# A change to a kernel

A Trainium2 kernel in Tile. Each change is traced through the code before it is run; then its result is given, and at the end why.

## The inputs

From the reference program:

~~~python
kernel_name = 'mk_seq_preln_d4_jaxref_r8_f74b08'
~~~

The reference program's inputs, by name, type and shape:

~~~text
L0_attn_hidden_states: float32 [8, 512, 128]
L0_attn_Wq: float32 [128, 128]
L0_attn_bq: float32 [128]
L0_attn_Wk: float32 [128, 128]
L0_attn_bk: float32 [128]
L0_attn_Wv: float32 [128, 128]
L0_attn_bv: float32 [128]
L0_attn_Wo: float32 [128, 128]
L0_attn_bo: float32 [128]
L0_ffn_w_gate: float32 [352, 128]
L0_ffn_w_up: float32 [352, 128]
L0_ffn_w_down: float32 [128, 352]
L1_attn_Wq: float32 [128, 128]
L1_attn_Aq: float32 [128, 8]
L1_attn_Bq: float32 [8, 128]
L1_attn_Wk: float32 [128, 128]
L1_attn_Ak: float32 [128, 8]
L1_attn_Bk: float32 [8, 128]
L1_attn_Wv: float32 [128, 128]
L1_attn_Av: float32 [128, 8]
L1_attn_Bv: float32 [8, 128]
L1_attn_Wp: float32 [128, 128]
L1_ffn_w1_w: float32 [512, 128]
L1_ffn_w1_s: float32 [512]
L1_ffn_w2_w: float32 [512, 128]
L1_ffn_w2_s: float32 [512]
L1_ffn_h1_w: float32 [512, 512]
L1_ffn_h1_s: float32 [512]
L1_ffn_h2_w: float32 [512, 512]
L1_ffn_h2_s: float32 [512]
L1_ffn_w3_w: float32 [128, 512]
L1_ffn_w3_s: float32 [128]
L2_attn_W_qkv: float32 [384, 128]
L2_ffn_W_r: float32 [128, 128]
L2_ffn_W_k: float32 [128, 128]
L2_ffn_W_v: float32 [128, 128]
L2_ffn_mu_r: float32 [128]
L2_ffn_mu_k: float32 [128]
L3_attn_W_in: float32 [512, 128]
L3_attn_conv_w: float32 [256, 1, 4]
L3_attn_conv_b: float32 [256]
L3_attn_W_x: float32 [32, 256]
L3_attn_B_log: float32 [256, 16]
L3_attn_W_out: float32 [128, 256]
L3_attn_ln_g: float32 [128]
L3_attn_ln_b: float32 [128]
L3_ffn_W_Q: float32 [128, 128]
L3_ffn_W_K: float32 [128, 128]
L3_ffn_W_O: float32 [128, 128]
L3_ffn_W_inv: float32 [128, 128]
L3_ffn_V_fwd: float32 [8, 128, 64]
L3_ffn_W_fwd: float32 [8, 128, 64]
L3_ffn_U_fwd: float32 [8, 128, 64]
L3_ffn_b_fwd: float32 [8, 128]
L3_ffn_V_inv: float32 [8, 128, 64]
L3_ffn_W_inv_exp: float32 [8, 128, 64]
L3_ffn_U_inv: float32 [8, 128, 64]
L3_ffn_b_inv: float32 [8, 128]
L3_ffn_router_w1: float32 [128, 128]
L3_ffn_router_b1: float32 [128]
L3_ffn_router_w2: float32 [8, 128]
L3_ffn_router_b2: float32 [8]
L3_ffn_alpha_bi: float32 []
L3_ffn_expert_bias: float32 [8]
~~~

## The kernel

This version passes the check below. Parts that the changes do not touch are left out, as marked.

~~~python
import math
from contextlib import ExitStack
import concourse.bass as bass
import concourse.tile as tile
from concourse import mybir
from concourse._compat import with_exitstack
from concourse.masks import make_causal_mask, make_identity
F32 = mybir.dt.float32
BF16 = mybir.dt.bfloat16
U32 = mybir.dt.uint32
F32R = mybir.dt.float32r
ENG = mybir.EngineType
ENGINES = {ENG.PE, ENG.Activation, ENG.DVE, ENG.Pool, ENG.SP}
# ... lines 14 to 16 left out
PSUM = bass.MemoryType.PSUM
P = 128
B, T, D = 8, 512, 128
NT = T // P
NH, DH = 16, 8
NG = 4
BIG = 1.0e30
MROW = 31
CROW = 8
R1, R2 = 62, 64
# ... lines 27 to 38 stand in the diff
BACKLOG, AHEAD = 0.0, 0.3
LAP, PASS = 1, 1
HELD = {}
PE, ACT, DVE, POOL, SP = "PE", "ACT", "DVE", "POOL", "SP"
def _free(ap):
    n = 1
    for k in ap.shape[1:]:
        n *= k
    return n
class Engine:
    def __init__(self, plan, key, engine):
        self._plan, self._key, self._engine = plan, key, engine
# ... lines 51 to 56 left out
class Pieces:
    def __init__(self, plan, tiles):
        self.plan, self.free, self.seen = plan, list(tiles), None
    def ready(self, n):
        if len(self.free) < n:
            return None
        if self.seen is None:
            self.seen = sorted(self.plan.idle(t) for t in self.free)
        return self.seen[n - 1] if n else 0.0
    def take(self):
        t = min(self.free, key=self.plan.idle)
        self.free.remove(t)
        return t
    def give(self, *ts):
        self.free.extend(ts)
class Plan:
    TABLES = {AF.Exp: "exp", AF.Tanh: "exp", AF.Gelu: "gelu"}
    def __init__(self):
        self.t = {k: 0.0 for k in (PE, ACT, DVE, POOL, SP)}
        self.dma, self.table = 0.0, None
        self.landed = [0.0] * 8
        self.tiles, self.others = {}, {}
        self.pools = {}
        self.streams, self.done = [], set()
        self.began, self.tiling, self.group = 0.0, (P, P), [None, 0.0, 0]
        self.loads, self.work, self.warm, self.filler = {}, [], [], None
    def keys(self, ap):
        return [ap.name]
    def idle(self, ap):
        return max(max(self.tiles.get(k, (0.0, 0.0))) for k in self.keys(ap))
    def written(self, ap):
        return max(self.tiles.get(k, (0.0, 0.0))[0] for k in self.keys(ap))
    def cost(self, key, op, out, ins):
        n = _free(out)
        bank = any(a.name.startswith("bank") for a in ins)
# ... lines 92 to 118 left out
    def enter(self, key, op, args, kw):
# ... lines 120 to 151 left out
        for a in aps + [out]:
            for k in self.keys(a):
                for d in (False, True):
                    if not (dma if d else key == PE):
                        self.others[k, d] = max(self.others.get((k, d), 0.0), end)
        for a in aps:
            for k in self.keys(a):
                w, r = self.tiles.get(k, (0.0, 0.0))
                self.tiles[k] = (w, max(r, end))
        for k in self.keys(out) + ([] if also is None else self.keys(also)):
            w, r = self.tiles.get(k, (0.0, 0.0))
            self.tiles[k] = (max(w, end), r)
    def array(self, op, ready, n, lhsT):
        rows, cols = (P, P) if lhsT is None else (lhsT.shape[0], _free(lhsT))
        full = lhsT is not None and lhsT.dtype == F32
        tiling = (P if rows > 64 else 64, P if cols > 64 else 64 if cols > 32 else 32)
        key = (n, full, tiling)
        if key == self.group[0] and self.group[2] < P * P // (tiling[0] * tiling[1]):
            begin = max(self.group[1], ready + LOAD)
            self.group[2] += 1
        else:
            begin = self.earliest(ready, tiling)
            begin = max(self.t[PE], self.fill_wait(begin, ready, tiling))
            self.group = [key if tiling != (P, P) else None, begin, 1]
        slow = self.slow(begin)
        if lhsT is None:
            time, work = 0.109, 0.109
        else:
            time = n * CYCLE * (4 if full else 1)
            work = time * min(rows, P) / P * min(cols, P) / P
            if full:
                time = max(time, 0.223 if tiling[1] == P else 0.11)
        self.began, self.tiling = begin, tiling
        self.t[PE] = max(self.t[PE], begin + time * slow)
        self.worked(begin, work)
        return begin + time * slow + 0.165 + 0.05
    def earliest(self, ready, tiling):
        slow = self.slow(self.t[PE])
        free = self.began if tiling == self.tiling else self.t[PE] + DRAIN * slow
        return max(self.t[PE], max(ready, free) + LOAD * slow)
    def slow(self, t):
        k = int(t / WINDOW)
        while len(self.warm) <= k:
            self.warm.append(self.loads.get(len(self.warm) - 1, 0.0) >= BUSY * WINDOW)
        return 1 if self.warm[k] else 2
    def worked(self, t, work):
        k = int(t / WINDOW)
# ... lines 199 to 218 stand in the diff
        kind = name.rstrip("0123456789_")
        n = int("".join(c for c in name[len(kind) :].split("_")[0] if c.isdigit()) or 0)
        if kind in ("shift", "values"):
            kind += str(ORDER[n // 2] // B)
            n = 0
        held = HELD.get(kind, 0.0) + OLDER * (n if kind in ("quant", "f", "tern", "mix", "ssm", "out") else 0)
        self.streams.append([name, held, gen, set(after), None])
    def begins(self, s):
        key, tiles, counts, when, tiling, then = s[4]
        if when is not None and not when():
# ... lines 229 to 232 left out
        for what, n in counts.items():
            if what == "spare":
                r = 0.0 if len(self.pools["slot"].free) >= (n() if callable(n) else n) else None
            else:
                r = self.pools[what].ready(n)
            if r is None:
                return None
            t = max(t, r)
        if key == PE:
            t = self.earliest(t, tiling)
            late = max(0.0, min(self.t[k] for k in then) - t - AHEAD) if then else 0.0
            return t + (0.0 if tiling == self.tiling else CHANGE) + BACKLOG * late + s[1]
        return max(t, self.t[key]) + OTHER + s[1]
    def run(self):
        while self.streams:
            new = next((s for s in self.streams if s[4] is None and s[3] <= self.done), None)
            if new is None:
                for p in self.pools.values():
                    p.seen = None
                ready = [(self.begins(s), i, s) for i, s in enumerate(self.streams) if s[4] is not None]
                ready = [r for r in ready if r[0] is not None]
                assert ready, [(s[0], s[4] and (s[4][0], s[4][2]), s[3] - self.done) for s in self.streams]
                new = min(ready)[2]
            self.cur = new[0]
            try:
                new[4] = next(new[2])
            except StopIteration:
                self.streams.remove(new)
                self.done.add(new[0])
def need(key, *tiles, when=None, tiling=(P, P), then=(), **counts):
    return key, tiles, counts, when, tiling, then
@with_exitstack
def tile_transformer(ctx: ExitStack, tc: tile.TileContext, d: dict, out: bass.AP, layout: dict):
    plan = Plan()
    pe, act, dve = Engine(plan, PE, tc.nc.tensor), Engine(plan, ACT, tc.nc.scalar), Engine(plan, DVE, tc.nc.vector)
    pool, sp = Engine(plan, POOL, tc.nc.gpsimd), Engine(plan, SP, tc.nc.sync)
    fixed = ctx.enter_context(tc.tile_pool(name="fixed", bufs=1))
    small = ctx.enter_context(tc.tile_pool(name="small", bufs=6))
    psum = ctx.enter_context(tc.tile_pool(name="psum", bufs=1, space=PSUM))
    dram = ctx.enter_context(tc.tile_pool(name="dram", bufs=1, space=bass.MemoryType.DRAM))
    ctx.enter_context(tc.manual_schedule(engines=ENGINES))
    def const(shape, name, dtype=F32):
        return fixed.tile(shape, dtype, name=name, tag=name)
    slots = plan.pools["slot"] = Pieces(plan, [const([P, T], f"s{i}") for i in range(N_SLOTS)])
    banks = plan.pools["bank"] = Pieces(plan, [psum.tile([P, 512], F32, tag=f"bank{i}", name=f"bank{i}_") for i in range(8)])
# ... lines 278 to 296 stand in the diff
    def first_of(what, b, n, younger):
        return lambda: n if all(f"{what}{i}" in plan.done for i in range(b)) else younger
    rws = plan.pools["rw"] = Pieces(plan, [const([P, T], f"rw{i}", F32R) for i in range(2)])
    shared = const([P, T], "shared", F32R)
    bb = const([64, P], "bb", F32R)
    def parts(ap, n):
        return ap.rearrange("p (n c) -> p n c", n=n)
    x_in = d["x"].rearrange("(b t p) d -> b p t d", b=B, p=P)
    x_out = out.rearrange("(b t p) d -> b p t d", b=B, p=P)
    xs = [const([P, NT, D], f"x{b}") for b in range(B)]
    tabs = {}
    def source(pack, field):
        off, n = layout[pack][field]
        return d[pack][:, off : off + n]
    def load(engine, dst, pack, *fields):
        off = layout[pack][fields[0]][0]
        end = sum(layout[pack][fields[-1]])
        rows = d[pack].shape[0]
        engine.dma_start(out=dst[0:rows, 0 : end - off], in_=d[pack][:, off:end])
        for f in fields:
            o, n = layout[pack][f]
            tabs[pack, f] = dst[0:rows, o - off : o - off + n]
    def w(pack, field):
        return tabs[pack, field]
    def row(field):
        off, n = layout["rows"][field]
# ... lines 323 to 325 left out
    sp.dma_start(out=xs[0], in_=x_in[0])
    wa = slots.take()
    load(act, wa, "l0a", "WqT", "WkT", "WvT", "WoT")
    fresh = [slots.take() for _ in range(2)]
    for engine, t, n in ((sp, fresh[0], "qconst"), (act, fresh[1], "kconst")):
        dve.memset(t, 0.0)
        for j in range(2):
            engine.dma_start(out=t[64 * j + 32 : 64 * j + 48], in_=source("l0a", n)[CROW : CROW + 16])
    for j in range(2):
        sp.dma_start(
            out=fresh[1][64 * j + R1 : 64 * j + R1 + 2],
            in_=source("l0a", "kconst").rearrange("(m r) t -> m r t", r=32)[2 * j : 2 * j + 2, MROW],
        )
    n_rows = d["rows"].shape[0]
    rows_t = const([P, n_rows], "rows")
# ... lines 341 to 344 left out
    def moments(src, name, eps=1e-5):
# ... lines 346 to 350 left out
        ve = small.tile([P, NT], F32, tag="ve", name=f"ve_{name}")
        pool.tensor_scalar(ve, mv[:, :, 1], eps, None, ALU.add)
        rstd = small.tile([P, NT], F32, tag="rstd", name=f"rstd_{name}")
        pool.tensor_tensor(rstd, ve, nhalf, ALU.pow)
        return mv, rstd
    def normalized(src, nm, engine, spare=0):
        yield need(DVE, src, slot=1, spare=spare)
        xn = slots.take()
        mv, rstd = moments(src, nm)
        yield need(POOL if engine is pool else DVE, rstd)
        for t in range(NT):
            engine.tensor_scalar(
                parts(xn, NT)[:, t, :], src[:, t, :], mv[:, t, 0:1], rstd[:, t : t + 1], ALU.subtract, ALU.mult
            )
        return xn
    def transposed(src, spare=0):
        yield need(PE, src, bank=1, slot=1, spare=spare)
        ps, dst = banks.take(), slots.take()
        for t in range(NT):
            pe.transpose(ps[:, t * P : (t + 1) * P], src[:, t * P : (t + 1) * P], ident)
        evacuate(dst, ps)
        banks.give(ps)
        return dst
    def normal_transposed(src, nm, engine, spare=0):
        xn = yield from normalized(src, nm, engine, spare)
        xT = yield from transposed(xn, spare)
        slots.give(xn)
        return xT
    def evacuate(dst, ps, scale=None):
        if plan.t[ACT] <= plan.t[DVE]:
            act.activation(dst, ps, AF.Copy if scale is None else AF.Identity, **({} if scale is None else {"scale": scale}))
        elif scale is None:
            dve.tensor_copy(dst, ps)
        else:
            dve.tensor_scalar(dst, ps, scale, None, ALU.mult)
    def tokens(ps):
        return ps.rearrange("p (t d) -> p t d", t=NT)
    def add_to_x(b, ps):
        dve.tensor_tensor(xs[b], tokens(ps), xs[b], ALU.add)
    qs = [const([P, 4, T], f"q{i}", F32R) for i in range(3)]
    ks = [const([P, 4, T], f"k{i}", F32R) for i in range(3)]
    vas = [const([P, NT, 8, 3, 16], f"va{i}") for i in range(2)]
    for va in vas:
# ... lines 394 to 410 stand in the diff
        for j in range(2):
            at = 64 * j + row
            engine.dma_start(out=raw(dst[at : at + n]), in_=raw(src.unsqueeze(1).to_broadcast([n, 4, T])))
    def strip(va, tj, h):
        return va[:, tj, h // 2, h % 2 : h % 2 + 2, :].rearrange("p c v -> p (c v)")
    def prep(e):
        kind, b = divmod(e, B)
        L, nm = layers[kind], f"a{e}"
        yield need(DVE, when=lambda: b in loaded)
        xn = yield from normalized(xs[b], nm, L["engine"] if b else dve)
        xT = yield from transposed(xn)
        slots.give(xn)
        xTs[e] = xT
        for which, scale in (("q", 1.0 / math.sqrt(DH)), ("k", 1.0)):
            yield need(PE, xT, bank=1, slot=3, when=lambda: "bq" in plan.done)
            ps, f, hi, lo = banks.take(), slots.take(), slots.take(), slots.take()
            pe.matmul(ps, lhsT=L[f"w{which}"], rhs=xT, start=True, stop=True)
            if L[f"b{which}"] is None:
                act.mul(f, ps, scale)
            else:
                act.activation(f, ps, AF.Identity, bias=L[f"b{which}"], scale=scale)
            banks.give(ps)
            engine = dve if place[e] == 0 and which == "k" else pool
            engine.tensor_copy(hi.bitcast(F32R), f)
            engine.tensor_tensor(lo.bitcast(F32R), f, hi, ALU.subtract)
            slots.give(f)
            yield need(SP, hi, lo)
            m = spread[which, place[e] % 2]
            for i, c in enumerate((hi, lo)):
                dst = m[:, i::2, :] if which == "q" else m[:, 2 * i : 2 * i + 2, :]
                sp.dma_start(out=raw(dst), in_=c.unsqueeze(1).to_broadcast([P, 2, T]))
            slots.give(hi, lo)
        prepared.add(e)
    def biased(e):
        b = e % B
        yield need(POOL, layers[0]["x_bias"], xs[b])
        pool.tensor_tensor(xs[b], xs[b], layers[0]["x_bias"].unsqueeze(1).to_broadcast([P, NT, D]), ALU.add)
    def arrive(i):
        e, hb = ORDER[i // 2], i % 2
        for which, bufs in (("q", qs), ("k", ks)):
            m, dst = spread[which, i // 2 % 2], bufs[i % 3]
            yield need(SP, m, when=lambda: e in prepared and (i < 3 or i - 3 in left))
            kind = (e // B, hb if e // B == 1 else 0)
            if which == "q" and rows_in[i % 3] != kind:
                rows_in[i % 3] = kind
                layers[e // B]["rows"](i % 3, hb)
            v = raw(m.rearrange("(x j y e) c t -> j (e c) x y t", x=2, j=2, y=4))
            for j in range(2):
                sp.dma_start(out=raw(dst[64 * j : 64 * j + 32]), in_=v[j][:, hb])
        arrived.add(i)
    def project_values(e):
        L, xT, va = layers[e // B], xTs.pop(e), vas[place[e] % 2]
        yield need(PE, xT, bank=1)
        psv = banks.take()
        for t in range(NT):
            pe.matmul(psv[:, t * D : (t + 1) * D], lhsT=xT[:, t * P : (t + 1) * P], rhs=L["wv"], start=True, stop=True)
        act.copy(va[:, :, :, 0:3:2, 0:DH], psv.rearrange("p (t x s e) -> p t x s e", t=NT, s=2, e=DH))
        banks.give(psv)
# ... lines 469 to 490 stand in the diff
        e, hb = ORDER[i // 2], i % 2
        kind = e // B
        causal, tri = kind < 2, kind == 1
        L, nm = layers[kind], f"a{i}"
        q, k = qs[i % 3], ks[i % 3]
        mx = small.tile([P, NT, 2, 4], F32, tag="mx", name=f"mx_{nm}", bufs=3)
        for ti in range(NT):
            n = P * (ti + 1) if causal else T
            ng = T // n if n <= 256 else 1
            for p0 in range(0, 4, ng):
                yield need(PE, q, k, bank=2, when=lambda: i in arrived, tiling=(64, P), then=(DVE,))
                pair = [banks.take() for j in range(2)]
                sc = [ps[:, 0 : ng * n].rearrange("p (g n) -> p g n", g=ng) for ps in pair]
                for gi in range(ng):
                    for j in range(2):
                        rows = slice(64 * j, 64 * j + R1)
                        pe.matmul(
                            sc[j][:, gi, :], lhsT=q[rows, p0 + gi, ti * P : (ti + 1) * P],
                            rhs=k[rows, p0 + gi, 0:n], start=gi == 0,
                            stop=gi == ng - 1 and (not tri or ng == 1), skip_group_check=ng > 1,
                        )
                for c in range(2 if tri and ng > 1 else 0):
                    for j in range(2):
                        rows, o = slice(64 * j, 64 * j + 64), n - P + 64 * c
                        pe.matmul(
                            sc[j][:, :, o : o + 64], lhsT=L["eyes"][rows, c, :],
                            rhs=L["masks"][rows].unsqueeze(1).to_broadcast([64, ng, 64]),
                            start=False, stop=c == 1, skip_group_check=True,
                        )
                for j in range(2):
                    if tri and ng == 1:
                        dve.tensor_tensor_reduce(
                            out=sc[j][:, 0, :], in0=sc[j][:, 0, :], in1=L["later"][:, T - n : T], scale=1.0,
                            scalar=-BIG, op0=ALU.add, op1=ALU.max, accum_out=mx[:, ti, j, p0 : p0 + 1],
                        )
                    else:
                        dve.tensor_reduce(mx[:, ti, j, p0 : p0 + ng], sc[j], AX.X, ALU.max)
                banks.give(*pair)
        m2 = mx.rearrange("p t j x -> p t (j x)")
        if kind == 0:
# ... lines 531 to 536 stand in the diff
            pe.transpose(ps[0:8, ti * P : (ti + 1) * P], m2[:, ti, :], ident)
        act.mul(m0[0:8].bitcast(F32R), ps[0:8, :], -1.0)
        yield need(DVE, ps, m0)
        dve.scalar_tensor_tensor(m1[0:8].bitcast(F32R), ps[0:8, :], -1.0, m0[0:8], ALU.mult, ALU.subtract)
        banks.give(ps)
        yield need(SP, m1)
        for j in range(2):
            for c in range(2):
                at = 64 * j + R1 + c
                sp.dma_start(out=raw(q[at : at + 1]), in_=(m0, m1)[c][4 * j : 4 * j + 4])
        slots.give(m0, m1)
    contexts = {}
    def values(i):
        e, hb = ORDER[i // 2], i % 2
        kind, b = divmod(e, B)
        block, causal, tri = kind == 0, kind < 2, kind == 1
        L, va = layers[kind], vas[i // 2 % 2]
        q, k = qs[i % 3], ks[i % 3]
# ... lines 555 to 561 stand in the diff
        def sums(s, tj, et):
            i0 = P * tj if causal else 0
            for u in range(2):
# ... lines 565 to 571 stand in the diff
                opened.append(av)
        def triangle(s, tj, et):
            yield need(POOL, *et)
            for t in et:
                d = t[:, P * tj : P * (tj + 1)]
                pool.affine_select(
                    out=d, in_=d, compare_op=ALU.is_ge, fill=0.0, base=0, pattern=[[1, P]], channel_multiplier=-1
                )
        av, waiting = None, []
        for s in range(2):
            for tj in range(NT):
                i0 = P * tj if causal else 0
                et = []
                for u in range(2):
                    yield need(PE, q, k, bank=2, slot=2, tiling=(64, P), then=(ACT,))
                    p = 2 * u + s
                    pair = [banks.take() for j in range(2)]
                    for j, ps in enumerate(pair):
                        rows = slice(64 * j, 64 * j + R2)
                        pe.matmul(
                            ps[:, i0:T], lhsT=k[rows, p, tj * P : (tj + 1) * P], rhs=q[rows, p, i0:T],
                            start=True, stop=True,
                        )
                    for j, ps in enumerate(pair):
                        t = slots.take()
                        act.activation(t[:, i0:T], ps[:, i0:T], AF.Exp)
                        et.append(t)
                    banks.give(*pair)
                    if tri and u == 0 and waiting:
                        yield from triangle(*waiting[-1])
                if av is None:
                    yield need(PE, bank=1)
                    av = banks.take()
                if len(waiting) == LAG + RUN - 1:
                    yield need(PE, waiting[RUN - 1][2][3], va, tiling=(P, 32))
                    for w3 in waiting[:RUN]:
# ... lines 608 to 625 stand in the diff
        while waiting:
            n = min(RUN, len(waiting))
            yield need(PE, waiting[n - 1][2][3], va, tiling=(P, 32))
            if n == len(waiting):
                opened[:] = [t for t in opened if t is not av]
# ... lines 631 to 648 stand in the diff
                f"att{e}", whole(e, contexts.pop(e)),
# ... lines 650 to 655 stand in the diff
        banks.give(av)
        yield need(PE, cT, bank=1)
        ps = banks.take()
# ... lines 659 to 666 stand in the diff
            cx.rearrange("p (t h e) -> p t h e", t=NT, h=NH)[:, :, 8 * hb : 8 * hb + 8, :], pv[:, :, :, 0:DH],
            rc.to_broadcast([P, NT, 8, DH]), ALU.mult,
        )
        banks.give(ps)
    def whole(e, cx):
        kind, b = divmod(e, B)
        wo = layers[kind]["wo"]
        if wo is None:
            yield need(POOL, cx)
# ... lines 676 to 680 left out
        yield need(PE, cT, bank=1)
        ps = banks.take()
# ... lines 683 to 689 left out
    al = dram.tile([2, NH, T], F32R, tag="al", name="al")
    masks = const([P, 64], "masks", BF16)
    eyes = const([P, 2, P], "eyes", BF16)
    def first_rows():
        for i in range(3):
            yield need(DVE, fresh[1])
            dve.tensor_copy(ks[i], fresh[1].unsqueeze(1).to_broadcast([P, 4, T]))
            yield need(ACT, fresh[0])
            act.copy(qs[i], fresh[0].unsqueeze(1).to_broadcast([P, 4, T]))
        slots.give(*fresh)
    def causal_rows(i, h):
        const_rows(sp, qs[i], 32, r16[0])
        const_rows(sp, ks[i], 32, r16[1])
        for c in range(2):
            for j in range(2):
                sp.dma_start(
# ... lines 706 to 708 left out
    def full_rows(i, h):
        const_rows(sp, qs[i], 32, r16[2])
    def block_tables():
        off = layout["l0a"]
        table = d["l0a"].rearrange("(m r) c -> m r c", r=32)
        biases = []
        for engine, n in ((sp, "bq"), (act, "bk")):
            bc = const([P, 1], f"{n}c")
            for g in range(NG):
                col = off[n][0] + g
                engine.dma_start(out=bc[32 * g : 32 * g + 32], in_=table[:, 0:DH, col : col + 1])
            biases.append(bc)
# ... lines 721 to 730 stand in the diff
    def block_tables_late():
        yield need(SP)
        sp.dma_start(out=rows_t, in_=d["rows"].partition_broadcast(P))
        bvc = const([P, 1], "bvc")
        at = layout["rows"]["bv"][0]
        act.dma_start(out=bvc, in_=d["rows"][at : at + D].unsqueeze(1))
        yield need(DVE, bvc, slot=1)
        bvb = slots.take()[:, 0:P]
        dve.tensor_copy(bvb, bvc.to_broadcast([P, P]))
        yield need(PE, bvb, w("l0a", "WoT"), rows_t, bank=1)
        psb = banks.take()
# ... lines 742 to 767 stand in the diff
            sp.dma_start(out=xs[b], in_=x_in[b])
            loaded.add(b)
    def causal_tables():
        yield need(SP, slot=4)
        lw, lo, lo2, wm = slots.take(), slots.take(), slots.take(), slots.take()
        load(sp, lw, "l1a", "WqT", "WkT", "WvT", "WpT")
        load(sp, lo, "lora", "Bq", "Aq", "Bk")
        load(sp, lo2, "lora", "Ak", "Bv", "Av")
        merged = {}
        for i, n in enumerate("qkv"):
# ... lines 778 to 785 left out
        yield need(POOL, slot=2)
        st, st2 = slots.take(), slots.take()
        off = layout["l1a"]
        slope = const([NH, 1], "slope")
        for j in range(2):
            for p in range(8):
                h4, hm = 2 * (p // 4) + j, p % 4
                col = off["slope"][0] + h4
                sp.dma_start(
                    out=slope[8 * j + p : 8 * j + p + 1], in_=d["l1a"][32 * hm + CROW : 32 * hm + CROW + 1, col : col + 1]
                )
        ramp = st[0:NH]
        col = off["jrow"][0]
        sp.dma_start(out=ramp, in_=d["l1a"][CROW, col : col + T].partition_broadcast(NH))
        yield need(DVE, ramp, slope)
        dve.tensor_scalar(ramp, ramp, slope, None, ALU.mult)
        high = st2[0:NH]
        dve.tensor_copy(high.bitcast(F32R), ramp)
        dve.tensor_tensor(ramp.bitcast(F32R), ramp, high, ALU.subtract)
        sp.dma_start(out=raw(al[0]), in_=high)
        sp.dma_start(out=raw(al[1]), in_=ramp)
        n64 = T // 64
        for i, cuts in enumerate((((128, -64, 1, 0.0), (-65, 64, -1, 0.0)), ((-65, 64, -1, -BIG),))):
            yield need(POOL, st2)
# ... lines 810 to 832 left out
        for j in range(2):
            at = slice(64 * j, 64 * j + 64)
# ... lines 835 to 837 left out
        layers[1] = dict(
            wq=merged["q"], wk=merged["k"], wv=merged["v"], wo=wm[:, 3 * D : 4 * D], bq=None, bk=None, x_bias=None,
            masks=masks, eyes=eyes, later=lt, rows=causal_rows, engine=dve,
        )
    def full_tables():
        yield need(SP, slot=2)
# ... lines 844 to 846 left out
        sp.dma_start(out=raw(r16[2]), in_=wm[0:16])
# ... lines 848 to 855 left out
        layers[2] = dict(
            wq=ws[0], wk=ws[1], wv=ws[2], wo=None, bq=None, bk=None, x_bias=None, rows=full_rows, engine=pool,
        )
# ... lines 859 to 863 left out
        yield need(ACT, src, slot=2, spare=spare)
# ... lines 865 to 871 left out
    def fp4_scales(amax, nm):
        nb = amax.shape[-1]
        def per_block(tag):
            return small.tile([P, 4 * NBLK_I], F32, tag=tag, name=f"{tag}_{nm}", bufs=3)[:, 0:nb]
# ... lines 876 to 896 left out
        yield need(DVE, mag, slot=2, spare=spare)
# ... lines 898 to 911 left out
    def amax_tile(nm, nb):
        return small.tile([P, 4 * NBLK_I], F32, tag="amax", name=f"amax_{nm}", bufs=3)[:, 0:nb]
    def fp4(src, nb, nm, spare=4):
# ... lines 915 to 920 left out
        yield need(SP, slot=3)
# ... lines 922 to 936 left out
        yield need(SP, slot=1, spare=8)
        nat = slots.take()
        sp.dma_start(out=nat[:, 0:I_FFN], in_=d["l0f"][:, off + 6 * D : off + 6 * D + I_FFN])
        wq = yield from fp4(nat, NBLK_I, "wd")
        yield need(PE, wq, bank=1)
        ps = banks.take()
# ... lines 943 to 948 left out
    def fp4_ffn(b):
        nm = f"f{b}"
# ... lines 951 to 955 left out
        amax, found, done, scales = amax_tile(f"h{nm}", 4 * NBLK_I), {}, {}, []
        def at(ap, c):
            o, n = KCH[c]
            return ap[:, o // 4 : (o + n) // 4]
        def chunk(c):
# ... lines 961 to 976 left out
            found[c] = yield from fp4_begin(h, at(amax, c), first_of("fp4", b, 2, 8))
        def scaled():
            slots.give(xT)
            scales.extend((yield from fp4_scales(amax, f"h{nm}")))
        def turned(c):
            o, n = KCH[c]
            hq = yield from fp4_end(*found[c], at(scales[0], c), at(scales[1], c), first_of("fp4", b, 2, 7))
# ... lines 984 to 987 left out
            evacuate(hT[0:n], ps[0:n])
            banks.give(ps)
            slots.give(hq)
            done[c] = hT
        names = [f"{nm}_{c}" for c in range(3)]
        turns = [f"turn{nm}_{c}" for c in range(3)]
        for c in range(3):
            plan.add(names[c], chunk(c), after=[names[c - 2]] if c > 1 else ())
        plan.add(f"scale{nm}", scaled(), after=names)
        for c in range(3):
            plan.add(turns[c], turned(c), after=[f"scale{nm}"] + ([turns[c - 2]] if c > 1 else []))
        def last():
            hTs = [done[c] for c in range(3)]
            yield need(PE, *hTs, bank=1)
            ps = banks.take()
            for t in range(NT):
                for c, (o, n) in enumerate(KCH):
                    pe.matmul(
                        ps[:, t * D : (t + 1) * D], lhsT=hTs[c][0:n, t * P : (t + 1) * P],
                        rhs=fp4_w["down"][0:n, c * D : (c + 1) * D], start=c == 0, stop=c == 2,
                    )
            slots.give(*hTs)
            yield need(DVE, ps)
# ... lines 1011 to 1019 stand in the diff
        slots.give(fp4_w["gate"], fp4_w["up"], fp4_w["down"])
        return
        yield
    tern = {}
    def ternary_weights():
        w3 = None
        for n in ("w3T", "w1T", "w2T", "h1T", "h2T"):
            o, size = layout["l1f"][n]
            got = []
            for i in range(size // T):
                yield need(SP, slot=1, spare=10)
                t = slots.take()
                sp.dma_start(out=t, in_=d["l1f"][:, o + i * T : o + (i + 1) * T])
                got.append(t)
            tern[n] = got
        sc = const([P, 16], "tscales")
        load(sp, sc, "l1f", "w1_s", "w2_s", "h1_s", "h2_s")
        yield need(POOL, sc, tern["w3T"][0])
        w3 = tern["w3T"][0]
        pool.tensor_tensor(
            parts(w3, 4), parts(w3, 4), row("w3_s").unsqueeze(1).to_broadcast([P, 4, D]), ALU.mult
        )
        hs = const([P, 8], "thalves")
# ... lines 1043 to 1045 left out
    def ternary_ffn(b):
        nm = f"t{b}"
        xT = yield from normal_transposed(xs[b], nm, dve, first_of("tern", b, 2, 12))
# ... lines 1049 to 1051 left out
        for c in range(4):
            yield need(PE, xT, bank=2, slot=1, spare=room, then=(ACT,))
# ... lines 1054 to 1062 left out
            h.append(a)
# ... lines 1064 to 1084 left out
        ps = banks.take()
# ... lines 1086 to 1124 left out
        yield need(PE, bl, t, bank=1)
        ps = banks.take()
# ... lines 1127 to 1130 left out
        yield need(PE, bl, bank=1, slot=1)
        ps, mix = banks.take(), slots.take()
# ... lines 1133 to 1141 left out
        yield need(POOL, slot=2, spare=8)
# ... lines 1143 to 1160 left out
        yield need(PE, sm, bank=1, slot=1)
        ps, nat = banks.take(), slots.take()
# ... lines 1163 to 1168 left out
        yield need(SP, slot=1)
# ... lines 1170 to 1201 left out
        yield need(SP, slot=2, spare=7)
# ... lines 1203 to 1209 left out
        sp.dma_start(out=st[0:16, 0:P], in_=d["r16"][:, bo : bo + P])
# ... lines 1211 to 1213 left out
        yield need(PE, st, bank=1)
        ps = banks.take()
# ... lines 1216 to 1218 left out
        yield need(PE, st, bank=1)
        ps = banks.take()
# ... lines 1221 to 1237 left out
    def channel_mix(b):
        nm = f"c{b}"
# ... lines 1240 to 1250 left out
        yield need(PE, mixed[0], bank=1, slot=1)
# ... lines 1252 to 1259 left out
        yield need(PE, mixed[1], bank=1, slot=1)
# ... lines 1261 to 1267 left out
        yield need(PE, kr, bank=1)
# ... lines 1269 to 1280 left out
    def ssm(b):
        nm = f"s{b}"
# ... lines 1283 to 1350 left out
    def experts(b):
        nm = f"m{b}"
        xT = yield from normal_transposed(xs[b], nm, pool, first_of("out", b, 2, 9))
        yield need(DVE, xT, slot=1)
# ... lines 1355 to 1397 left out
        yield need(POOL, ex, slot=1)
# ... lines 1399 to 1403 left out
        yield need(PE, e4, bank=1, rw=1)
        ps, rw = banks.take(), rws.take()
# ... lines 1406 to 1413 left out
        yield need(PE, rw, bank=1)
# ... lines 1415 to 1425 left out
        for t in range(NT):
            pe.matmul(
                acc[:, t * D : (t + 1) * D], lhsT=rw[0:64, t * P : (t + 1) * P], rhs=bb,
                start=t == 0, stop=False, skip_group_check=True,
            )
        opened.append(acc)
        for c in range(4):
            cs = slice(c * P, (c + 1) * P)
            prs = []
            for br in range(2):
                yield need(PE, kT, bank=1, slot=1, spare=2, then=(ACT,))
# ... lines 1437 to 1446 left out
                prs.append(pr)
            yield need(PE, rw, bank=2, tiling=(64, P), then=(DVE,))
            pair = [banks.take() for br in range(2)]
            for br, ps in enumerate(pair):
                rows = slice(64 * br, 64 * br + 64)
                pe.matmul(ps, lhsT=shared[rows, cs], rhs=rw[rows], start=True, stop=True)
            for ps, pr in zip(pair, prs):
                dve.tensor_tensor(pr, ps, pr, ALU.mult)
            banks.give(*pair)
# ... lines 1456 to 1458 left out
            waiting = [(br, c, pr) for br, pr in enumerate(prs)]
        slots.give(xT, kT)
        rws.give(rw)
        for br, u3 in enumerate(waiting):
            yield need(PE, u3[2])
            if br:
                opened[:] = [t for t in opened if t is not acc]
            up(*u3, br == 1)
        yield need(DVE, acc)
        add_to_x(b, acc)
        banks.give(acc)
        yield need(SP, xs[b])
        sp.dma_start(out=x_out[b], in_=xs[b])
    plan.add("bq", block_tables())
# ... lines 1473 to 1480 stand in the diff
    plan.add("fullw", full_tables(), after=["att10"])
    plan.add("latew", late_weights(), after=["fullw", "tern4"])
    plan.add("expertw", expert_weights(), after=["latew", "tern7"])
    plan.add("blockend", block_end(), after=["att7"])
    plan.add("fp4end", fp4_free(), after=[f"fp4{b}" for b in range(B)])
    plan.add("ternend", ternary_end(), after=[f"tern{b}" for b in range(B)])
    before = {1: "fp4", 2: "tern"}
    tables = {0: None, 1: "causal", 2: "fullw"}
    for n, e in enumerate(ORDER):
        kind, b = divmod(e, B)
        after = [tables[kind]] if kind else []
        if kind:
            after.append(f"{before[kind]}{b}")
        if n:
            after.append(f"prep{ORDER[n - 1]}")
        if n > 1:
            after.append(f"arr{2 * n - 3}")
        plan.add(f"prep{e}", prep(e), after)
        if kind == 0:
            plan.add(f"bias{e}", biased(e), [f"prep{e}", "bias"])
        plan.add(
            f"pv{n}", project_values(e), [f"prep{e}"] + ([f"half{2 * n - 3}", f"pv{n - 1}"] if n > 1 else [])
        )
# ... lines 1504 to 1510 stand in the diff
        plan.add(f"mix{b}", channel_mix(b), [f"att{2 * B + b}", "latew"])
        plan.add(f"ssm{b}", ssm(b), [f"mix{b}"] + ([f"ssm{b - 2}"] if b > 1 else []))
        plan.add(f"out{b}", experts(b), [f"ssm{b}", "expertw"] + ([f"out{b - 2}"] if b > 1 else []))
    plan.run()
def _laid_out(i):
    import numpy as np
    f = np.float32
    def chunks(a):
        return a.reshape(-1, P, a.shape[1]).transpose(1, 0, 2).reshape(P, -1)
    def cols(v):
        return v.reshape(-1, P).T
    def head_rows(v):
        a = np.zeros((NG, 4, 32), f)
        a[:, :, :DH] = v.reshape(NG, 4, DH)
        return a.reshape(NG, P).T
# ... lines 1526 to 1535 left out
    qconst[:, CROW : CROW + nb] = blk[None, :] == bs[:, None]
    kconst[:, CROW : CROW + nb] = np.where(bs[:, None] < blk[None, :], -big, f(0))
    kconst[:, MROW] = 1
    vkeys = np.zeros((4, 32, 4, 32), f)
    for h in range(4):
        vkeys[h, CROW : CROW + nb, h, :] = -big
        for v in range(nb - 1):
            vkeys[h, CROW + v, h, v] = 0
        vkeys[h, MROW, h, :] = 1
    later = np.zeros((T, 4, 32), f)
    later[:, :, : nb - 1] = (blk[:, None] > bs[None, : nb - 1])[:, None, :]
    own = np.zeros((4, 32, NG, 4), f)
    for h in range(4):
        own[h, :, :, h] = 1
    floor = np.zeros((P, 1), f)
    floor[P - 32 :] = -3.0e38
    start = 2.0 ** (-(2.0 ** -(math.log2(NH) - 3)))
    slopes = np.array([start * start**h for h in range(NH)], f).reshape(NG, 4)
    slope, jrow = np.zeros((4, 32, NG), f), np.zeros((4, 32, T), f)
# ... lines 1555 to 1607 left out
    rows = {
# ... lines 1609 to 1637 left out
~~~

## The check

Each version is built for the chip and then run in the instruction-level simulator with its race detector on. The run must end, and the outputs must be finite and agree with the reference within bounds. A version can fail by a data race, a semaphore race, a deadlock, NaN or inf, wrong values, a read of memory that it has not written, or a refusal by the build. The simulator fills memory that was never written with NaN and refuses most reads of bytes that still belong to an earlier tile. Tile gives a tile its slot at its first write; tiles of one tag take their slots in the order in which the code first writes them, while other ready work may be reordered; a deadlock over slots is found when the kernel is built.

## Change 1, to the kernel above

~~~diff
--- before.py
+++ after.py
@@ -27,12 +27,13 @@
 I_FFN = 352
 NBLK_I = I_FFN // 16
 KCH = ((0, 128), (128, 128), (256, 96))
-N_SLOTS = 55
+N_SLOTS = 54
 ROUND_HALVES = 1.5 * 2.0**22
 ORDER = tuple(range(3 * B))
 CYCLE, LOAD, DRAIN = 1 / 2400, 0.1, 0.1
 WINDOW, BUSY, ENOUGH = 3.413, 0.375, 0.5
-FILLS, SPARE = (512, 256, 128), 0.5
+FILLS = (512, 256, 128)
+SPARE, SPARE_SLOW = 0.5, 0.25
 CHANGE, OLDER, OTHER = 0.2, 0.0, 0.0
 RUN = 1
 LAG = 1
@@ -199,20 +200,27 @@
         self.loads[k] = self.loads.get(k, 0.0) + work
         self.work.append((t, work))
     def fill_wait(self, begin, ready, tiling):
-        while self.filler is not None and begin - self.t[PE] > SPARE:
-            t = self.t[PE] if self.tiling == (P, P) else self.t[PE] + (DRAIN + LOAD)
-            slow = self.slow(t)
+        while self.filler is not None:
+            slow = self.slow(self.t[PE])
+            spare = SPARE if slow == 1 else SPARE_SLOW
+            if begin - self.t[PE] <= spare:
+                break
+            t = max(self.t[PE], self.began + LOAD * slow)
             while self.work and self.work[0][0] < t - WINDOW:
                 self.work.pop(0)
             if sum(w for _, w in self.work) >= ENOUGH * WINDOW:
                 self.t[PE] = min(begin, t + 0.1)
                 continue
-            n = next((n for n in FILLS if t + n * CYCLE * slow + SPARE / 2 < begin), None)
-            if n is None or not self.filler(n):
+            back = 0.0 if tiling == self.tiling else (DRAIN + LOAD) * slow
+            n = next((n for n in FILLS if t + n * CYCLE * slow + back < begin), None)
+            if n is None:
                 break
-            self.began, self.tiling, self.group = t, (P, P), [None, 0.0, 0]
+            share = self.filler(n, self.tiling)
+            if not share:
+                break
+            self.began, self.group = t, [None, 0.0, 0]
             self.t[PE] = t + n * CYCLE * slow
-            self.worked(t, n * CYCLE)
+            self.worked(t, share * n * CYCLE)
             begin = max(begin, self.earliest(ready, tiling))
         return begin
     def add(self, name, gen, after=()):
@@ -278,19 +286,28 @@
     idle_a = const([P, P], "idle_a", BF16)
     idle_b = const([P, T], "idle_b", BF16)
     opened = []
-    def fill(n):
+    def fill(n, tiling):
         if plan.t[PE] < plan.written(idle_b):
-            return False
-        o = [t for t in banks.free if plan.idle(t) <= plan.t[PE]]
+            return 0
+        rows, cols = tiling
+        o = sorted((t for t in banks.free if plan.idle(t) <= plan.t[PE]), key=plan.idle, reverse=True)[: P // rows]
         if o:
-            tc.nc.tensor.matmul(max(o, key=plan.idle)[:, 0:n], lhsT=idle_a, rhs=idle_b[:, 0:n], start=True, stop=True)
-        elif opened:
-            tc.nc.tensor.matmul(
-                opened[0][:, 0:n], lhsT=idle_a, rhs=idle_b[:, 0:n], start=False, stop=False, skip_group_check=True
-            )
-        else:
-            return False
-        return True
+            for i, t in enumerate(o):
+                at = slice(rows * i, rows * i + rows)
+                for c in range(0, P, cols):
+                    tc.nc.tensor.matmul(
+                        t[c : c + cols, 0:n], lhsT=idle_a[at, 0:cols], rhs=idle_b[at, 0:n], start=True, stop=True
+                    )
+            return len(o) * rows / P
+        if opened:
+            at = slice(0, rows)
+            for c in range(0, P, cols):
+                tc.nc.tensor.matmul(
+                    opened[0][c : c + cols, 0:n], lhsT=idle_a[at, 0:cols], rhs=idle_b[at, 0:n], start=False, stop=False,
+                    skip_group_check=True,
+                )
+            return rows / P
+        return 0
     dve.memset(idle_a, 0.0)
     dve.memset(idle_b, 0.0)
     plan.filler = fill
@@ -394,17 +411,22 @@
         pool.memset(va, 0.0)
         for c in (0, 2):
             pool.memset(va[:, :, :, c, DH : DH + 1], 1.0)
-    own, floor = const([P, NG, 4], "own"), const([P, 1], "floor")
-    pool.memset(own, 0.0)
-    for h in range(4):
-        pool.memset(own[32 * h : 32 * h + 32, :, h], 1.0)
+    beyond, every = const([P, P], "beyond"), const([P, P], "every")
+    count, floor = const([P, NT, 1], "keycount"), const([P, 1], "floor")
+    pool.memset(beyond, 0.0)
+    for a in range(1, 4):
+        pool.memset(beyond[32 * a : 32 * a + 32, 0 : 32 * a], 1.0)
+    pool.memset(every, 1.0)
+    for a in range(4):
+        for t in range(NT):
+            pool.memset(count[32 * a : 32 * a + 32, t], T - 32.0 * (4 * t + a + 1))
     pool.memset(floor, 0.0)
     pool.memset(floor[P - 32 : P], -3.0e38)
     spread = {(n, i): dram.tile([P, 4, T], F32R, tag=f"m{n}{i}", name=f"m{n}{i}") for n in "qk" for i in range(2)}
     layers = {}
     place = {e: n for n, e in enumerate(ORDER)}
     rows_in = [(0, 0)] * 3
-    xTs, sums_of = {}, {}
+    xTs, sums_of, masked = {}, {}, {}
     loaded, prepared, arrived, left = {0, 1}, set(), set(), set()
     def const_rows(engine, dst, row, src):
         n = src.shape[0]
@@ -469,22 +491,15 @@
         slots.give(xT)
         if e >= B:
             return
-        yield need(DVE, when=lambda: "keys" in plan.done)
-        yield need(PE, va, w("l0a", "later"), bank=1, slot=1)
+        yield need(PE, va, bank=1, slot=1)
         psu, vs = banks.take(), slots.take()
-        for tj in range(NT):
-            for x in range(4):
-                c = tj * P + 32 * x
+        for ti in range(NT):
+            for tj in range(ti, NT):
                 pe.matmul(
-                    psu[32 * x : 32 * x + 32, 0:P], lhsT=w("l0a", "later")[:, c : c + 32],
-                    rhs=va[:, tj, x // 2 : 8 : 2, x % 2 : x % 2 + 2, :].rearrange("p g c v -> p g (c v)"),
-                    start=tj == 0, stop=tj == NT - 1, skip_group_check=True,
+                    psu[:, ti * P : (ti + 1) * P], lhsT=every if tj > ti else beyond, rhs=va[:, tj, :, 0:3:2, 0:DH],
+                    start=tj == ti, stop=tj == NT - 1,
                 )
-        dve.tensor_tensor(
-            vs.rearrange("p (g x c) -> p g x c", g=NG, x=4),
-            psu[:, 0:P].rearrange("p (g c) -> p g c", g=NG).unsqueeze(2).to_broadcast([P, NG, 4, 32]),
-            own.unsqueeze(3).to_broadcast([P, NG, 4, 32]), ALU.mult,
-        )
+        evacuate(vs, psu)
         banks.give(psu)
         sums_of[e] = vs
     def shift(i):
@@ -531,6 +546,11 @@
             yield need(DVE, mx)
             dve.tensor_scalar(m2[:, 0 : NT - 1], m2[:, 0 : NT - 1], 0.0, None, ALU.max)
             dve.tensor_scalar(m2[:, NT - 1], m2[:, NT - 1], floor, None, ALU.max)
+            em = small.tile([P, NT, 8, 1], F32, tag="em", name=f"em_{nm}", bufs=5)
+            dve.tensor_scalar(em.rearrange("p t x o -> p t (x o)"), m2, -1.0, 0.0, ALU.mult, ALU.min)
+            yield need(ACT, em)
+            act.activation(em, em, AF.Exp)
+            masked[i] = em
         yield need(PE, m2, bank=1, slot=2)
         ps, m0, m1 = banks.take(), slots.take(), slots.take()
         for ti in range(NT):
@@ -555,7 +575,6 @@
         if hb == 0:
             yield need(ACT, slot=1)
             contexts[e] = slots.take()
-        vs = sums_of.get(e)
         def add(u, j, lhsT, rhs, i0, first, last):
             r = 32 * (2 * j + u)
             pe.matmul(av[r : r + 32, i0:T], lhsT=lhsT, rhs=rhs, start=first, stop=last, skip_group_check=True)
@@ -565,7 +584,7 @@
                 for j in range(2):
                     add(
                         u, j, strip(va, tj, 8 * hb + 4 * j + 2 * u + s), et[2 * u + j][:, i0:T], i0,
-                        s == 0 and tj == 0, not block and s == 1 and tj == NT - 1,
+                        s == 0 and tj == 0, s == 1 and tj == NT - 1,
                     )
             slots.give(*et)
             if s == 0 and tj == 0:
@@ -608,18 +627,6 @@
                         sums(*w3)
                     waiting = waiting[RUN:]
                 waiting.append((s, tj, et))
-        evs = []
-        if block:
-            yield need(PE, q, bank=2, slot=2, tiling=(64, P))
-            pair = [banks.take() for j in range(2)]
-            for n in range(4):
-                for j, ps in enumerate(pair):
-                    rows = slice(64 * j, 64 * j + R2)
-                    pe.matmul(ps, lhsT=L["vkeys"][rows, n, :], rhs=q[rows, n, :], start=n == 0, stop=n == 3)
-            for ps in pair:
-                evs.append(slots.take())
-                act.activation(evs[-1], ps, AF.Exp)
-            banks.give(*pair)
         left.add(i)
         if tri:
             yield from triangle(*waiting[-1])
@@ -631,18 +638,6 @@
             for w3 in waiting[:n]:
                 sums(*w3)
             waiting = waiting[n:]
-        if block:
-            yield need(PE, vs, *evs, tiling=(P, 32))
-            v4 = vs.rearrange("p (x c v) -> p x c v", x=8, c=4)
-            for s in range(2):
-                for u in range(2):
-                    for j in range(2):
-                        h = 8 * hb + 4 * j + 2 * u + s
-                        strip4 = v4[:, h // 2, 2 * (h % 2) : 2 * (h % 2) + 2, :].rearrange("p c v -> p (c v)")
-                        add(u, j, strip4, evs[j], 0, False, s == 1)
-            slots.give(*evs)
-            if hb:
-                slots.give(sums_of.pop(e))
         plan.add(f"half{i}", half(e, hb, av, contexts[e]))
         if hb:
             plan.add(
@@ -650,6 +645,20 @@
                 after=[f"half{i - 1}", f"half{i}"] + ([f"bias{e}"] if block else []),
             )
     def half(e, hb, av, cx):
+        i = 2 * place[e] + hb
+        if i in masked:
+            yield need(POOL, slot=1)
+            em, mk, vs = masked.pop(i), slots.take(), sums_of[e]
+            m4 = mk.rearrange("p (t x v) -> p t x v", t=NT, v=16)
+            v4 = vs.rearrange("p (t h e) -> p t h e", t=NT, h=NH)[:, :, 8 * hb : 8 * hb + 8, :]
+            pool.tensor_tensor(m4[:, :, :, 0:DH], v4, em.to_broadcast([P, NT, 8, DH]), ALU.mult)
+            pool.tensor_tensor(
+                m4[:, :, :, DH : DH + 1], em, count.unsqueeze(2).to_broadcast([P, NT, 8, 1]), ALU.mult
+            )
+            if hb:
+                slots.give(sums_of.pop(e))
+        else:
+            mk = None
         yield need(ACT, av, slot=1)
         cT = slots.take()
         act.copy(cT, av)
@@ -659,8 +668,11 @@
         for t in range(NT):
             pe.transpose(ps[:, t * P : (t + 1) * P], cT[:, t * P : (t + 1) * P], ident)
         slots.give(cT)
-        yield need(DVE, ps)
+        yield need(DVE, ps, *([] if mk is None else [mk]))
         pv = ps.rearrange("p (t x v) -> p t x v", t=NT, v=16)
+        if mk is not None:
+            dve.tensor_tensor(pv[:, :, :, 0 : DH + 1], pv[:, :, :, 0 : DH + 1], m4[:, :, :, 0 : DH + 1], ALU.add)
+            slots.give(mk)
         rc = small.tile([P, NT, 8, 1], F32, tag="rc", name=f"rc_a{e}_{hb}", bufs=3)
         dve.reciprocal(rc, pv[:, :, :, DH : DH + 1])
         dve.tensor_tensor(
@@ -721,10 +733,9 @@
         sp.dma_start(out=xs[1], in_=x_in[1])
         bq = const([P, 1], "bqs")
         x_bias = const([P, D], "x_bias")
-        vkeys = parts(shared, 4)
         layers[0] = dict(
             wq=w("l0a", "WqT"), wk=w("l0a", "WkT"), wv=w("l0a", "WvT"), wo=w("l0a", "WoT"), bq=bq, bk=biases[1],
-            x_bias=x_bias, vkeys=vkeys, rows=None, engine=pool,
+            x_bias=x_bias, rows=None, engine=pool,
         )
         yield need(DVE, biases[0])
         dve.tensor_scalar(bq, biases[0], 1.0 / math.sqrt(DH), None, ALU.mult)
@@ -742,26 +753,6 @@
         pe.matmul(psb[:, 0:D], lhsT=bvb, rhs=w("l0a", "WoT"), start=True, stop=True)
         dve.tensor_tensor(layers[0]["x_bias"], psb[:, 0:D], row("bo"), ALU.add)
         banks.give(psb)
-    def block_keys():
-        yield need(SP, slot=1)
-        later = slots.take()
-        freed[0] = [wa, later]
-        load(sp, later, "l0a", "later")
-    def block_vkeys():
-        yield need(POOL, slot=1)
-        vst = slots.take()
-        pool.memset(vst, 0.0)
-        v4 = parts(vst, 4)
-        src = source("l0a", "vkeys").rearrange("(s r) c -> r s c", r=32)
-        yield need(SP, vst)
-        for j in range(2):
-            sp.dma_start(out=v4[64 * j + 32 : 64 * j + 48], in_=src[CROW : CROW + 16])
-            for c in range(2):
-                r = 64 * j + 62 + c
-                sp.dma_start(out=v4[r : r + 1], in_=src[MROW : MROW + 1])
-        yield need(DVE, vst)
-        dve.tensor_copy(layers[0]["vkeys"], v4)
-        slots.give(vst)
     def load_x():
         for b in range(2, B):
             yield need(SP, when=lambda: 2 * b - 4 in arrived)
@@ -1011,9 +1002,8 @@
             add_to_x(b, ps)
             banks.give(ps)
         plan.add(f"fp4{b}", last(), after=turns)
-    freed = {}
     def block_end():
-        slots.give(*freed[0])
+        slots.give(wa)
         return
         yield
     def fp4_free():
@@ -1473,8 +1463,6 @@
     plan.add("rows", first_rows())
     plan.add("bias", block_tables_late(), after=["arr1"])
     plan.add("x", load_x(), after=["arr0"])
-    plan.add("keys", block_keys(), after=["arr0"])
-    plan.add("vkeys", block_vkeys(), after=["arr1"])
     plan.add("causal", causal_tables(), after=["half3"])
     plan.add("fp4w", fp4_weights(), after=["shift0"])
     plan.add("ternw", ternary_weights(), after=["att5", "causal"])
@@ -1504,7 +1492,7 @@
         for i in (2 * n, 2 * n + 1):
             plan.add(f"arr{i}", arrive(i), [f"arr{i - 1}"] if i else ["rows"])
             plan.add(f"shift{i}", shift(i), [f"prep{e}"] + ([f"shift{i - PASS}"] if i >= PASS else []))
-            plan.add(f"values{i}", values(i), [f"shift{i}", f"pv{n}", "vkeys"] + ([f"values{i - LAP}"] if i >= LAP else []))
+            plan.add(f"values{i}", values(i), [f"shift{i}", f"pv{n}"] + ([f"values{i - LAP}"] if i >= LAP else []))
     for b in range(B):
         plan.add(f"quant{b}", fp4_ffn(b), [f"att{b}", "fp4w"] + ([f"quant{b - 1}"] if b else []))
         plan.add(f"tern{b}", ternary_ffn(b), [f"att{B + b}", "ternw"] + ([f"tern{b - 2}"] if b > 1 else []))
~~~

### Trace

1. Hunks in order.
- Constants: `N_SLOTS` 55 to 54; `SPARE_SLOW` added.
- `fill_wait`: timing model; the filler receives `self.tiling` and returns a share.
- `fill`: zero matmuls in the current tiling, into free banks or `opened[0]`.
- Tables: `own` goes; `beyond`, `every` [128,128] and `count` [128,4,1] come, by Pool memsets; dict `masked`.
- `project_values`: 10 matmuls fill four 128-column regions of `psu`; `evacuate(vs, psu)`.
- `shift`: tile `em`, tag "em", bufs=5.
- `values`: `vs`, `evs` and the `vkeys` matmuls go; `stop` moves to s=1, tj=3.
- `half`: Pool writes `mk`; DVE adds it into PSUM `pv`.
- `block_keys`, `block_vkeys`, `freed` and streams "keys", "vkeys" go.

2. Space. One slot of 2048 B leaves, and `own` (64 B). `beyond` and `every` add 512 B each, `count` 16 B, `em` 5 × 128 B. The total per partition falls by about 400 B.

3. Fill into free banks. Tilings in use: (128,128), (64,128), (128,32); `array` also allows (64,64), (64,32), (128,64). For (64,128), `o` holds at most 2 banks; i=0 uses rows 0:64 into one bank, i=1 rows 64:128 into another. Does a bank receive two row tiles at once? The Trainium skill, TensorE: Matmul & The Clock Gate, gives concurrency to matmuls in distinct row groups, and Tile adds only queue order between TensorE writes. Within one fill each row tile has its own bank. A bank that was taken goes back to `banks.free` only after its evacuation was traced, so the next fill into it waits on that reader. A second fill may give the same bank to the other row tile: `plan.idle` is not updated by `tc.nc.tensor.matmul`, so the sort is unchanged while the set is; a bank turning idle between fills goes to the front and shifts the former front bank from rows 0:64 to rows 64:128. That pairs two row tiles on one bank with no reader between. It depends on modelled times and cannot be run by hand; it stays a possible conflict.

4. After a fill, a real matmul with rows 64:128 (j=1 of a `pair`) may take a bank just filled from rows 0:64. `take` picks the minimum idle time, `fill` the maximum among idle banks; at the next take they meet only when few of the free banks are idle. With `pair` needing two and `av` holding one, that is possible, again by schedule.

5. Fill into `opened[0]`. `start=False` with zero operands adds 0.0. The group sizes: `av` was started by four 32-partition matmuls over `0:T` at s=0, tj=0, so all 128 partitions and columns 0:512 have bits set. For `acc`, `start=t == 0` clears the bank and t=0..3 write all 512 columns before `opened.append(acc)`. No fill meets unwritten columns. `opened[:]` drops `av` before the last `sums`, which now carries the `stop` for kind 0 as it did for kinds 1 and 2.

6. Tables. `beyond[32a:32a+32, 0:32a] = 1` for a=1..3: key partition in block a, query column in an earlier block. `count`: t=0, a=0 gives 512 − 32 = 480; t=1, a=2 gives 512 − 224 = 288; t=3, a=3 gives 0. These are the keys in later 32-blocks. Memsets start at partitions 0, 32, 64, 96 in SBUF, legal for Pool.

7. New matmuls. ti=0: tj=0 with `beyond`, start; tj=1..3 with `every`, stop at 3. ti=3: tj=3 alone, start and stop. Each region finishes before the next `start`; the Trainium skill, PSUM — Partial Sum Buffer, says that a start clears bits and keeps data, so finished regions survive. `rhs=va[:, tj, :, 0:3:2, 0:DH]` is [128, 8, 2, 8] = 128 columns, three free dims, column (x·2+s)·8+e, i.e. head 2x+s. `act.copy` wrote exactly those elements. All 512 columns of `psu` are written before `evacuate`. `vs` is then (t, h, e) with the query on the partition, as `v4` reads it.

8. Is the weight right? The old path computed exp(q-rows · `vkeys`), where `vkeys` holds 1 at rows 62, 63 (the −max pair), 0 or −big on block rows: exp(−m) per query for later blocks. New: `em` = exp(min(−m2, 0)). For ti < 3, m2 ≥ 0 after the clamp. For ti=3, `floor` is 0 on partitions 0:96 and −3e38 on 96:128; there m2 may be negative, the min caps `em` at 1, and `count` and `vs` are 0 (no later block; `beyond` columns 96:128 are zero). No inf times zero arises.

9. Head order of `em`. `m2` index is j·4+p. The DMA sends `m0[4j:4j+4]` to row 64j+62, slot p. In `values`, p = 2u+s and the head is 8hb+4j+2u+s, so index j·4+p is local head order, matching `v4[:, :, 8hb:8hb+8]`.

10. Layout of `pv`. `av` row r = 32(2j+u); strip for even h is c=0,1 (values in rows 0:16, zeros after); for odd h it is c=1,2 (values in rows 16:32). So x = 2(2j+u)+s = 4j+2u+s, column 8 the ones sum. `m4` uses the same x: columns 0:8 get `v4`·`em`, column 8 gets `em`·`count`. The add reads `m4[..., 0:9]`, all written.

11. Engines. Pool reads `vs`, `em`, `count`, writes `mk`: all SBUF. The DVE add has one PSUM input, an fp32 PSUM output, one SBUF input. `em` is written whole by DVE before ACT and Pool read it. `masked[i]` is set in `shift{i}`, before `values{i}` adds `half{i}`; `sums_of[e]` is set at the end of `pv{n}`, also a dependency.

12. Release of `vs`. hb=1 pops it; hb=0 reads `sums_of[e]` after one yield. `half{i-1}` is added when `values{i-1}` ends, and `values{i}` (LAP=1) starts only then and runs many steps. The first half needs one slot; the second has the same need and comes later in `streams`, so ties go to the first. No KeyError follows.

13. `em` slots. Write of em_i needs em_{i−5} released, by Pool in `half{i-5}`. `shift(i)` needs `i in arrived`, which needs i−3 in `left`; `values{i-3}` starts after `values{i-4}` ends. So `half{i-5}` was added before `values{i-4}` began, a full `values` earlier. Its Pool step needs one slot only and is traced long before `shift(i)` reaches `em`. Five buffers leave that margin.

14. Removed waits. "keys" guarded `later` of pack "l0a", now unread; `L["later"]` is layer 1's `lt`. `shared` lost the `vkeys` write; its later writer for `experts` is in lines left out. `block_end` now returns `wa` only. `values` lost "vkeys", which followed "arr1"; `shift{i}` still implies arrival.

15. Slots. The pool is one smaller, but `later`, `vst` and two `evs` are gone and `mk` takes one. `half` holds `mk` while asking for `cT`; in later layers the `spare` counts are unchanged and a planner stall with 54 cannot be summed.

16. Weighing. Values, layouts and first writes close in steps 6 to 11. The open risks are schedule-dependent: a row-tile bank conflict through `fill` (steps 3, 4), then a slot stall in the planner. The riskiest access is the tiled fill, held by `[: P // rows]` with one bank per `at`. No fault is certain; the forecast is a pass.

Verdict before the run: it passes the check (chance of passing: 70 in 100).

### Result

The version failed with a data race.

~~~text
PsumBankConflict: PSUM bank conflict (core 0): PE WRITE(bank2__124) and the earlier PE WRITE(bank2__124) both use PSUM bank 2, partitions 0-31, and nothing orders them: the earlier instruction is PE instruction #3575 and engine PE is only synchronized with PE instructions through #3565. PSUM collision: two Tensor Engine matmuls from different row tiles (stationary operands at SBUF partitions 0 and 64, tiling mode 64x128) write the same PSUM bank quadrant (partitions 0-127 and 0-127) without ordering. The PE array runs different row tiles of one tiling mode concurrently; on trn2 this is NRT error 1004 (PSUM_COLLISION) at 4 or more fp32 columns per matmul and silently wrong sums at 1-2 columns.
Prior Instruction I-7326 :  PE Matmult wait:S[Activation_49]>=1019 out=[dt.float32@bank2__124_set:[[512, 128], [1, 512]]] in=[dt.bfloat16@idle_b_131_set:[[512, 64], [1, 512]], dt.bfloat16@idle_a_130_set:[[128, 64], [1, 128]]] start_tensor_calc=True stop_tensor_calc=True tile_size=(64, 128) tile_position=(0, 0) ldweights=False 
Current Instruction I-7329 :  PE Matmult out=[dt.float32@bank2__124_set:[[512, 128], [1, 512]]] in=[dt.bfloat16@idle_b_131_set+32768:[[512, 64], [1, 512]], dt.bfloat16@idle_a_130_set+8192:[[128, 64], [1, 128]]] start_tensor_calc=True stop_tensor_calc=True tile_size=(64, 128) tile_position=(64, 0) ldweights=False 
~~~

## Trying a fix

Step 3 found this fault: I-7326 and I-7329 are two `idle_a` fills, bank2 moving from row tile 0 to row tile 64, PE #3575 synchronized only through #3565. Step 4's fill-to-pair case needs the same cure: no row-tiled fill into a free bank.

~~~diff
--- before.py
+++ after.py
@@ -291,5 +291,5 @@
             return 0
         rows, cols = tiling
-        o = sorted((t for t in banks.free if plan.idle(t) <= plan.t[PE]), key=plan.idle, reverse=True)[: P // rows]
+        o = sorted((t for t in banks.free if rows == P and plan.idle(t) <= plan.t[PE]), key=plan.idle, reverse=True)[: P // rows]
         if o:
             for i, t in enumerate(o):
~~~

Free banks are now filled only with 128 rows, one row tile. In 64-row tilings a fill goes to `opened[0]`, always from partition 0; no printed matmul writes `av` or `acc` from partition 64. Without an open bank the fill returns 0 and `fill_wait` breaks. No space is added. The modelled times move, so a different schedule could stall over 54 slots, and values the conflict hid remain unchecked; both seem less likely than a pass. Chance of passing: 77 in 100.

The patched version passed the check.

The run confirms that free banks filled only in 128-row tilings end the conflict; the patched version was not run on a chip. This cures the fault, for the pairs of step 4 too. The body of `up`, which is called before `acc` is read, stands in lines left out, so for its row tiles only the passing run speaks. Given up: fills into free banks in 64-row tilings, so without an open bank none is issued. The cause's "PE #3575 synchronized only through #3565" is misworded: #3575 is the earlier write, and #3565 is how far PE was synchronized.

## Why change 1 failed

The message and the Trainium skill, PSUM — Partial Sum Buffer, give the rule: different row tiles of one tiling mode may not write one quadrant of a bank at once, and at 4 or more fp32 columns this raises error 1004. A chip run would likely end with that status although only zeros are written (not run). Before the change every fill used all 128 rows, and a reader preceded each printed `banks.give(*pair)`.

The trace in hindsight. Step 3 stated the mechanism but left it as "a possible conflict", and step 16 closed it with "held by `[: P // rows]` with one bank per `at`". That slice holds only within one call; nothing ties a bank to a row tile across calls. The `while` loop of `fill_wait` calls the filler repeatedly while `self.t[PE]` advances, and the (64,128) tiling recurs in every `shift` and `values` over 48 halves. One reshuffle suffices, so the data race should have led the forecast.

To carry over. When matmuls are issued in row tiles into PSUM banks that are picked anew on each call, check across calls as well as within one: a quadrant of a bank must not pass from one row tile to another of the same tiling mode without a wait or an explicit drain that orders the two writes.
